# A change to a kernel

A Trainium2 kernel in raw Bass. Each change is traced through the code before it is run; then its result is given, and at the end why.

## The kernel

This version passes the check below. Parts that the changes do not touch are left out, as marked.

~~~python
import numpy as np
import concourse.bass as bass
from concourse import mybir
from contextlib import ExitStack, nullcontext
F32 = mybir.dt.float32
BF16 = mybir.dt.bfloat16
I32 = mybir.dt.int32
U32 = mybir.dt.uint32
U8 = mybir.dt.uint8
ALU = mybir.AluOpType
ACT = mybir.ActivationFunctionType
AX = mybir.AxisListType.X
P = 128
B, S, D = 4, 256, 128
T = B * S
NT = T // P
C = 64
EPS = 1e-5
def idle_matmuls(pe, keep, bank, times):
    for _ in range(times):
        pe.matmul(bank[:, 0:P], keep.identity[:], keep.iota[:], start=True, stop=True)
def clear_banks(pe, keep, banks):
    pe.wait_ge(keep.zero_made, 1)
    for bank in banks:
# ... lines 25 to 28 left out
    for engine in (block.sync, block.scalar, block.vector, block.tensor):
# ... lines 30 to 32 left out
        self.sem, self.n, self.top, self.mark = sem, 0, None, 0
    def add(self, instruction, by=1):
# ... lines 35 to 59 left out
class Scope:
# ... lines 61 to 87 left out
    def psum(self, name, shape, dtype=F32):
        return self.memory.enter_context(self.nc.psum_tensor(f"{self.name}_{name}", shape, dtype))
# ... lines 90 to 98 left out
def entry_tables(nc, keep, bank):
    with Scope(nc, "tables") as s:
        zeroed, identity_made = s.sem("zeroed"), s.sem("identity_made")
        with s.block() as block:
            @block.gpsimd
            def _(pool):
                pool.iota(keep.iota[:], pattern=[[1, P]], base=0, channel_multiplier=0,
                          allow_small_or_imprecise_dtypes=True)
                pool.iota(keep.iota_tiles[:], pattern=[[P, TILES]], base=0, channel_multiplier=0,
                          allow_small_or_imprecise_dtypes=True)
                pool.iota(keep.row[:], pattern=[[1, CHOSEN], [CHOSEN, NT]], base=FIRST_ROW, channel_multiplier=CHOSEN * NT,
                          allow_small_or_imprecise_dtypes=True)
                pool.iota(keep.spare[:], pattern=[[P, TILES]], base=SPARE, channel_multiplier=1,
                          allow_small_or_imprecise_dtypes=True)
                pool.memset(keep.identity[:], 0.0).then_inc(zeroed, 1)
# ... lines 114 to 116 left out
                pool.affine_select(out=keep.identity[:], in_=keep.identity[:], compare_op=ALU.not_equal, fill=1.0,
                                   base=0, pattern=[[-1, P]], channel_multiplier=1).then_inc(identity_made, 1)
            @block.tensor
            def _(pe):
                pe.wait_ge(identity_made, 1)
                idle_matmuls(pe, keep, bank, 7)
# ... lines 123 to 144 left out
        self.keep = keep
# ... lines 146 to 207 left out
        self.keep, self.w, self.scale, self.scores_rhs, self.values_rhs = keep, w, scale, scores_rhs, values_rhs
# ... lines 209 to 223 left out
        w, cols, before = self.w, slice(p * P, (p + 1) * P), self.kv_before[p]
# ... lines 225 to 361 left out
def latent_attention(nc, keep, name, scores_rhs, values_rhs, score_bias, rows, query, query_scale, alone, load_ahead, tables_ahead,
                     table_gate, route_of):
    heads, pairs, width, ring = 16, 8, 18, 3
    with Scope(nc, name) as s:
# ... lines 366 to 372 left out
        ps_scores = s.psum("ps_scores", [P, 2, heads, C])
        ps_turned = s.psum("ps_turned", [P, 2, 4, P])
        ps_out, ps_more = s.psum("ps_out", [P, 512]), s.psum("ps_more", [P, 512])
        parts = [slice(0, 2), slice(2, 4), slice(4, 8)]
        part_of = [0, 0, 1, 1, 2, 2, 2, 2]
        turned = [ps_turned[:, n].rearrange("p c k -> p (c k)") for n in range(2)]
        xn_banks, q_banks = [turned[0], turned[1], ps_more], [ps_out, turned[0], turned[1]]
# ... lines 380 to 382 left out
        sem = {n: s.sem(n) for n in names}
# ... lines 384 to 387 left out
        route = route_of(s, [v[:].rearrange("p t k -> p (t k)") for v in (xn_t, xn, q_t)],
                         (free[0], ps_more), (free[1], free[2]), *turned)
        def x_done(t):
            return sem["x_done"], t + 1
        with s.block() as block:
# ... lines 393 to 419 left out
            def _(pe):
                def turn_xn(n):
                    tiles = range(NT)[parts[n]]
                    pe.wait_ge(sem["xn_ready"], tiles[-1] + 1)
                    for c, t in enumerate(tiles):
                        mm = pe.transpose(xn_banks[n][:, c * P:(c + 1) * P], xn[:, t, :], keep.identity[:])
# ... lines 426 to 443 left out
                def turn_probs(t):
                    pe.wait_ge(sem["exp_done"], (alone + 1) * (t + 1))
                    for half in range(2):
# ... lines 447 to 450 left out
                        for p in range(4 * half, 4 * half + 4):
                            mm = pe.transpose(ps_turned[:, half, p % 4, :],
                                              e[:, t % ring, 2 * p:2 * p + 2, :].rearrange("p h k -> p (h k)"),
                                              keep.identity[:])
# ... lines 455 to 474 left out
                def turn_back(t):
# ... lines 476 to 480 left out
                    for n in range(2):
                        mm = pe.transpose(back[:, n * P:(n + 1) * P], out_t[:, t % 2, n, :], keep.identity[:])
# ... lines 483 to 520 left out
                idle_matmuls(pe, keep, route.idle, 3)
# ... lines 522 to 638 left out
def wide_attention(nc, keep, name, shared, ps, ops, gate, norm, e, alone, load_ahead, next_heads=None, lora_read=None,
                   route_of=None):
    heads, pairs, ring = 16, 8, 3
    with Scope(nc, name) as s:
# ... lines 643 to 652 left out
        sem = {n: s.sem(n) for n in names}
# ... lines 654 to 656 left out
        with s.block() as block:
# ... lines 658 to 680 left out
            def _(pe):
# ... lines 682 to 695 left out
                def turn_probs(t):
                    pe.wait_ge(sem["probs_ready"], t + 1)
                    for half in range(2):
# ... lines 699 to 702 left out
                        for p in range(4 * half, 4 * half + 4):
                            mm = pe.transpose(ps_turned[:, half, p % 4, :],
                                              e[:, t % ring, 2 * p:2 * p + 2, :].rearrange("p h k -> p (h k)"),
                                              keep.identity[:])
# ... lines 707 to 755 left out
                if route:
# ... lines 757 to 764 left out
                    idle_matmuls(pe, keep, route.idle, 3)
# ... lines 766 to 885 left out
RING = 8
class Routes:
    def __init__(self, nc, s, name, placed, placed_in_earlier=(), weighed=True):
# ... lines 889 to 892 left out
        self.scatters_after = [self.scatters_before[u] + scatters(placed, u) for u in range(RING)]
        self.scattered_by = [self.scatters_before[j % RING] + scatters(placed, j % RING, j) for j in range(TILES)]
        self.placed, self.late, self.weighed = placed, len(placed), weighed
        self.slot_weight = s.sb(f"{name}_slot_weight", [P, NT, 2]) if weighed else None
# ... lines 897 to 899 left out
        self.tokens = nc.dram_tensor(f"{name}_tokens", [T, D + 2 if weighed else D], F32, kind="Internal").ap()
# ... lines 901 to 921 left out
class RouteTables:
    def __init__(self, nc, s):
        self.before, self.ones = s.sb("before", [P, P], BF16), s.sb("ones", [P, P], BF16)
# ... lines 925 to 928 left out
    def gpsimd(self, pool, keep):
        pool.memset(self.ones[:], 1.0).then_inc(self.set, 1)
        pool.memset(self.lower[:], 1.0).then_inc(self.set, 1)
        pool.tensor_scalar(self.place[:], keep.iota[:], CENTRE, None, ALU.add).then_inc(self.made, 1)
# ... lines 933 to 941 left out
class Route:
    groups = ((0, 4), (4, 6), (6, 8))
    units = ((0, 3), (3, 5), (5, 6), (6, 7), (7, 8))
    def __init__(self, s, nc, keep, routes, router_t, gate, weighted, regions, turned, scored, counts, order):
        self.keep, self.routes, self.router_t, self.gate, self.weighted = keep, routes, router_t, gate, weighted
        self.turned, self.scored, self.counts, self.order, self.idle = turned, scored, counts, order, turned[0]
# ... lines 948 to 972 left out
        self.sem = {n: s.sem("route_" + n) for n in names}
        self.steps = Tally(self.sem["steps"])
        self.router_at = scored[0][:, 0:EXPERTS]
    def prepare(self, pool):
        made = self.sem["prepared"]
        pool.tensor_scalar(self.centring, self.keep.identity[:], -1.0 / P, None, ALU.add).then_inc(made, 1)
# ... lines 979 to 991 left out
    def turn(self, pe, n, ready):
# ... lines 993 to 995 left out
        for t in range(first, end):
            pe.wait_ge(*ready(t))
            mm = pe.transpose(self.turned[n % 2][:, (t - first) * P:(t - first + 1) * P], self.keep.x[:, t, :], self.keep.identity[:])
        mm.then_inc(self.sem["x_turned"], 1)
    def keep_turned(self, act, n):
        first, end = self.units[n]
        act.wait_ge(self.sem["x_turned"], n + 1)
        act.activation(self.xt[:, first:end, :].rearrange("p t k -> p (t k)"), self.turned[n % 2][:, 0:(end - first) * P], ACT.Copy)            .then_inc(self.sem["x_kept"], 1)
# ... lines 1004 to 1023 left out
    def choose(self, dve, g):
# ... lines 1025 to 1035 left out
        steps.add(dve.tensor_tensor(self.chosen[:, :, of, :],
                                    self.keep.iota[:, None, None, 0:EXPERTS].to_broadcast([P, CHOSEN, end - first, EXPERTS]),
# ... lines 1038 to 1060 left out
    def sync(self, sp):
        routes, sem = self.routes, self.sem
# ... lines 1063 to 1071 left out
        if routes.weighed:
# ... lines 1073 to 1079 left out
        sem, weight = self.sem, self.routes.weight
# ... lines 1081 to 1126 left out
    def list_rows(self, pe, idle):
        idle_matmuls(pe, self.keep, self.idle, idle)
# ... lines 1129 to 1134 left out
    def number(self, dve):
        keep, routes, steps, tables = self.keep, self.routes, self.steps, self.keep.route_tables
# ... lines 1137 to 1153 left out
        slots = self.slot_f.rearrange("p k t -> p (k t)")[:, :, None].to_broadcast([P, n, 8])
        then(dve.tensor_scalar(self.start, slots, ROUNDING, ROUNDING, ALU.add, ALU.subtract))
        then(dve.tensor_tensor(self.within, slots, self.start, ALU.subtract))
# ... lines 1157 to 1171 left out
        then(dve.tensor_tensor(self.past, keep.iota[:, 0:TILES, None].to_broadcast([P, TILES, EXPERTS - 1]),
# ... lines 1173 to 1185 left out
def move_tiles(pool, keep, sem, routes, slots, results, lag, beside=None):
    def scatter(j):
        u = j % RING
        pool.wait_ge(sem["result_kept"], j + 1)
        pool.indirect_dma_start(routes.results, bass.IndirectOffsetOnAxis(ap=routes.row_of[:, j:j + 1], axis=0),
                                results[:, u, :], None).then_inc(keep.scattered[u], 16)
    scattered = [j for j in range(TILES) if j not in routes.placed]
    for j in range(TILES):
        u = j % RING
        if j >= RING:
            pool.wait_ge(sem["weighed" if routes.weighed else "turned"], j - RING + 1)
            if routes.weighed:
                pool.wait_ge(sem["turned"], j - RING + 1)
            pool.wait_ge(keep.gathered[u], routes.gathers_before[u] + 16 * (j // RING))
        pool.indirect_dma_start(slots[:, u, :], None, routes.tokens,
# ... lines 1201 to 1213 left out
def wait_result_free(engine, keep, sem, routes, j):
    if j < RING:
        return
    if j - RING in routes.placed:
        engine.wait_ge(sem["placed"], routes.placed.index(j - RING) + 1)
    else:
        engine.wait_ge(keep.scattered[j % RING], routes.scattered_by[j])
def gelu_experts(nc, keep, name, routes, w, b1, b2, conv_weights, taps, load_ahead, next_operands, combine):
# ... lines 1222 to 1224 left out
    with Scope(nc, name) as s:
        slots, slots_t = s.sb("slots", [P, RING, D]), s.sb("slots_t", [P, 2, P])
# ... lines 1227 to 1229 left out
        ps = s.psum("ps", [P, 6, 512])
# ... lines 1231 to 1234 left out
        late_tiles = list(routes.placed)
        row_of, second = s.sb("row_of", [P, late]), s.sb("second", [P, late])
        second_i, onehot = s.sb("second_i", [P, late], U32), s.sb("onehot", [P, late, NT, P])
        distance = s.sb("distance", [P, late, NT])
        ps_x, ps_y = ps[:, 0], ps[:, 1]
        ps_1, ps_2 = [ps[:, 2], ps[:, 3]], [ps[:, 4], ps[:, 5]]
        names = ["turned", "slots_kept", "own1_kept", "own2_kept", "hidden1_made", "act1_done", "hidden2_made", "act2_done",
                 "result_made", "result_kept", "slot_steps", "onehot_made"]
        sem = {n: s.sem(n) for n in names}
        with s.block() as block:
            @block.gpsimd
            def _(pool):
# ... lines 1247 to 1249 left out
                move_tiles(pool, keep, sem, routes, slots, results, 8, beside)
            block.sync(load_ahead)
            @block.tensor
            def _(pe):
                def turn_slots(j, u, round, first=False):
                    pe.wait_ge(keep.gathered[u], 16 * (round + 1) + routes.gathers_before[u])
                    if not first:
                        pe.wait_ge(sem["slots_kept"], j)
                    pe.transpose(ps_x[:, 0:P], slots[:, u, :], keep.identity[:]).then_inc(sem["turned"], 1)
                def layer1(j, u, first=False):
                    pe.wait_ge(sem["slots_kept"], j + 1)
# ... lines 1261 to 1263 left out
                    for c in range(chunks):
                        mm = pe.matmul(ps_1[u][:, c * P:(c + 1) * P], own1[:, u, c, :], slots_t[:, u, :],
# ... lines 1266 to 1277 left out
                def layer3(j, u, e, first=False):
                    pe.wait_ge(sem["act2_done"], chunks * (j + 1))
                    if not first:
                        pe.wait_ge(sem["result_kept"], j)
                    for c in range(chunks):
                        mm = pe.matmul(ps_y[:, 0:D], act2[:, u, c, :],
                                       w3[:, bass.ds(e, 1), c, :].rearrange("d a h -> d (a h)"),
                                       start=(c == 0), stop=(c == chunks - 1))
                    mm.then_inc(sem["result_made"], 1)
                idle_matmuls(pe, keep, ps_y, 14)
# ... lines 1288 to 1314 left out
                for n, late_tile in enumerate(late_tiles):
                    pe.wait_ge(sem["onehot_made"], n + 1)
                    pe.wait_ge(sem["result_kept"], late_tile + 1)
                    for t in range(NT):
                        mm = pe.matmul(combine.late[t // 4][:, (t % 4) * D:(t % 4 + 1) * D], onehot[:, n, t, :],
# ... lines 1320 to 1323 left out
                idle_matmuls(pe, keep, ps_x, 18)
            @block.scalar
            def _(act):
# ... lines 1327 to 1336 left out
                def gelu2(j, u, first=False):
                    gelu(j, u, sem["hidden2_made"], sem["result_made"], ps_2, act2, b2, sem["act2_done"], first)
# ... lines 1339 to 1350 left out
            def _(dve):
                def own_weights(j, u, first=False):
                    e = expert_index(dve, routes, j)
                    if not first:
                        dve.wait_ge(sem["hidden1_made"], j - 1)
                    dve.tensor_copy(own1[:, u], w1[:, bass.ds(e, 1), :].rearrange("d a (c h) -> d (a c) h", h=P))\
                        .then_inc(sem["own1_kept"], 1)
                    if not first:
                        dve.wait_ge(sem["hidden2_made"], j - 1)
                    dve.tensor_copy(own2[:, u], w2[:, bass.ds(e, 1), :, :].rearrange("d a c h -> d (a c) h"))\
                        .then_inc(sem["own2_kept"], 1)
                def keep_slots(j, u, first=False):
                    dve.wait_ge(sem["turned"], j + 1)
                    if not first:
                        dve.wait_ge(sem["hidden1_made"], j - 1)
                    dve.tensor_copy(slots_t[:, u, :], ps_x[:, 0:P]).then_inc(sem["slots_kept"], 1)
                def keep_result(j, u):
                    e = expert_index(dve, routes, j)
                    dve.wait_ge(sem["result_made"], j + 1)
                    wait_result_free(dve, keep, sem, routes, j)
                    dve.tensor_tensor(results[:, u, :], ps_y[:, 0:D],
                                      b3[:, bass.ds(e, 1), :].rearrange("p a d -> p (a d)"), ALU.add)\
                        .then_inc(sem["result_kept"], 1)
                steps = Tally(sem["slot_steps"])
                def late_distances():
                    first = late_tiles[0]
                    steps.add(dve.tensor_copy(row_of[:], routes.row_of[:, first:TILES]))
                    steps.add(dve.tensor_scalar(second_i[:], routes.row_of[:, first:TILES], 1, None, ALU.bitwise_and))
                    steps.wait(dve)
                    steps.add(dve.tensor_copy(second[:], second_i[:]))
                    steps.wait(dve)
                    steps.add(dve.tensor_tensor(second[:], row_of[:], second[:], ALU.add))
                    steps.wait(dve)
                    steps.add(dve.tensor_scalar(row_of[:], second[:], 0.5 / NT, -1.0 / NT, ALU.mult, ALU.add))
                    steps.wait(dve)
                    for n in range(late):
                        steps.add(dve.tensor_scalar(distance[:, n, :], keep.iota_tiles[:, 0:NT], -1.0 / (NT * P),
                                                    row_of[:, n:n + 1], ALU.mult, ALU.add))
                    steps.wait(dve)
                def mark(n):
                    dve.tensor_tensor(onehot[:, n], keep.iota[:, None, :].to_broadcast([P, NT, P]),
                                      distance[:, n, :, None].to_broadcast([P, NT, P]), ALU.is_equal)\
                        .then_inc(sem["onehot_made"], 1)
                dve.wait_ge(w.loaded, 80)
                own_weights(0, 0, True)
                keep_slots(0, 0, True)
                own_weights(1, 1, True)
                keep_slots(1, 1, True)
                keep_slots(2, 0)
                for j in range(1, TILES - 2):
                    own_weights(j + 1, (j + 1) % 2)
                    keep_slots(j + 2, j % 2)
                    if j >= 2:
                        keep_result(j - 2, (j - 2) % RING)
                    kernels.vector(dve, j)
                    latent.vector(dve, j)
                    if j == 3:
                        late_distances()
                    if 5 <= j < 5 + late:
                        mark(j - 5)
                j = TILES - 2
                own_weights(j + 1, 0)
                for n in range(j - 2, TILES):
                    if n > j - 2:
                        latent.spread_keys(dve, n - j + 1)
                    if n == j:
                        latent.spread_keys(dve, B - 1)
                    if n == j - 1:
                        latent.finish_values(dve)
                    keep_result(n, n % RING)
def gated_experts(nc, keep, name, routes, w_in, w_out, loaded, loads, combine, beside_results=None):
    width = w_in.shape[2] // 2
    chunks, late = width // P, routes.late
    banks = 2 * width // 512
    with Scope(nc, name) as s:
        slots, slots_t = s.sb("slots", [P, RING, D + 2]), s.sb("slots_t", [P, 2, P])
        own, gated = s.sb("own", [P, 2, 2 * chunks, P]), s.sb("gated", [P, 2, chunks, P])
        results = s.sb("results", [P, RING, D])
        second_i, second = s.sb("second_i", [P, TILES], U32), s.sb("second", [P, TILES])
        row_f, token_f = s.sb("row_f", [P, TILES]), s.sb("token_f", [P, TILES])
        slot_gain, distance = s.sb("slot_gain", [P, RING]), s.sb("distance", [P, late, NT])
# ... lines 1432 to 1443 stand in the diff
        with s.block() as block:
            @block.gpsimd
            def _(pool):
                move_tiles(pool, keep, sem, routes, slots, results, 7)
            @block.tensor
            def _(pe):
                def turn_slots(j):
                    if j >= TILES:
# ... lines 1452 to 1460 stand in the diff
                    pe.wait_ge(sem["slots_kept"], j + 1)
                    pe.wait_ge(sem["own_kept"], j + 1)
                    if j >= 2:
                        pe.wait_ge(sem["gated_ready"], j - 1)
                    for c in range(2 * chunks):
                        mm = pe.matmul(ps_in[:, j % 2, c * P:(c + 1) * P], own[:, j % 2, c, :], slots_t[:, j % 2, :],
                                       start=True, stop=True)
                    mm.then_inc(sem["in_made"], 1)
                def down(j, e):
                    pe.wait_ge(sem["gated_ready"], j + 1)
                    if j >= 2:
                        pe.wait_ge(sem["result_kept"], j - 1)
                    for c in range(chunks):
                        mm = pe.matmul(ps_y[:, j % 2, 0:D], gated[:, j % 2, c, :],
                                       w_out[:, bass.ds(e, 1), c, :].rearrange("d a h -> d (a h)"),
                                       start=(c == 0), stop=(c == chunks - 1))
                    mm.then_inc(sem["result_made"], 1)
                def clear_late():
                    clear_banks(pe, keep, combine.late)
                def place(n, banks=range(2)):
                    j = late_tiles[n]
                    if banks[0] == 0:
                        pe.wait_ge(sem["onehot_made"], n + 1)
                        pe.wait_ge(sem["result_kept"], j + 1)
                    for bank in banks:
                        for t in range(4 * bank, 4 * bank + 4):
                            mm = pe.matmul(combine.late[bank][:, (t % 4) * D:(t % 4 + 1) * D], onehot[:, n, t, :],
                                           results[:, j % RING, :], start=False, stop=(n == late - 1),
                                           skip_group_check=True)
                        if n == late - 1:
                            mm.then_inc(combine.late_made, 1)
                        elif bank:
                            mm.then_inc(sem["placed"], 1)
                def beside(j):
                    if due and late_tiles[due[0][0]] <= j - 2:
# ... lines 1496 to 1503 stand in the diff
                turn_slots(0)
                up(0)
                turn_slots(1)
                if own_late_banks:
                    clear_late()
                for j in range(TILES):
                    up(j + 1)
                    if own_late_banks:
                        beside(j)
                    turn_slots(j + 2)
                    down(j, e)
                    if j + 1 < TILES:
                        e = expert_index(pe, routes, j + 1)
                if not own_late_banks:
                    pe.wait_ge(sem["gated_ready"], late_tiles[0] + 1)
                    clear_late()
                for n, bank in sorted(due, key=lambda d: (late_tiles[d[0]] > TILES - 3, d[1], d[0])):
                    place(n, (bank,))
            @block.scalar
            def _(act):
                def own_weights(j):
                    if j >= TILES:
                        return
                    e = expert_index(act, routes, j)
                    if j >= 2:
                        act.wait_ge(sem["in_made"], j - 1)
                    act.activation(own[:, j % 2].rearrange("d c h -> d (c h)"),
                                   w_in[:, bass.ds(e, 1), :].rearrange("d a h -> d (a h)"), ACT.Copy)\
                        .then_inc(sem["own_kept"], 1)
                def silu(j):
                    act.wait_ge(sem["in_made"], j + 1)
                    if j >= 2:
                        act.wait_ge(sem["result_made"], j - 1)
                    act.activation(gated[:, j % 2].rearrange("p c k -> p (c k)"), ps_in[:, j % 2, 0:width], ACT.Silu)\
                        .then_inc(sem["silu_done"], 1)
                act.wait_ge(loaded, loads)
                own_weights(0)
                own_weights(1)
                for j in range(TILES):
                    silu(j)
                    own_weights(j + 2)
            @block.vector
            def _(dve):
                def keep_slots(j):
                    if j >= TILES:
                        return
# ... lines 1550 to 1556 stand in the diff
                    dve.scalar_tensor_tensor(out=slot_gain[:, u:u + 1], in0=slots[:, u, D + 1:D + 2],
                                             scalar=second[:, j:j + 1], in1=slots[:, u, D:D + 1], op0=ALU.mult,
                                             op1=ALU.add).then_inc(sem["weighed"], 1)
                def multiply(j):
                    dve.wait_ge(sem["silu_done"], j + 1)
                    dve.tensor_tensor(gated[:, j % 2].rearrange("p c k -> p (c k)"),
                                      gated[:, j % 2].rearrange("p c k -> p (c k)"), ps_in[:, j % 2, width:2 * width],
                                      ALU.mult).then_inc(sem["gated_ready"], 1)
                def keep_result(j):
                    dve.wait_ge(sem["result_made"], j + 1)
                    wait_result_free(dve, keep, sem, routes, j)
                    dve.wait_ge(sem["weighed"], j + 1)
                    dve.tensor_scalar(results[:, j % RING, :], ps_y[:, j % 2, 0:D], slot_gain[:, j % RING:j % RING + 1],
                                      None, ALU.mult).then_inc(sem["result_kept"], 1)
                steps = Tally(sem["slot_steps"])
                def late_distances():
                    steps.add(dve.tensor_copy(row_f[:], routes.row_of[:]))
                    steps.wait(dve)
                    steps.add(dve.tensor_tensor(token_f[:], row_f[:], second[:], ALU.add))
                    steps.wait(dve)
                    steps.add(dve.tensor_scalar(row_f[:], token_f[:], 0.5 / NT, -1.0 / NT, ALU.mult, ALU.add))
                    steps.wait(dve)
                    for n, j in enumerate(late_tiles):
                        steps.add(dve.tensor_scalar(distance[:, n, :], keep.iota_tiles[:, 0:NT], -1.0 / (NT * P),
# ... lines 1581 to 1587 stand in the diff
                steps.wait(dve)
                steps.add(dve.tensor_copy(second[:], second_i[:]))
                steps.wait(dve)
                late_distances()
                keep_slots(0)
                keep_slots(1)
                multiply(0)
                keep_slots(2)
                for j in range(1, TILES):
                    multiply(j)
                    keep_result(j - 1)
                    if beside_results and j >= 8:
                        beside_results(dve, j - 8)
                    keep_slots(j + 2)
                    if j in marked_before:
                        mark(marked_before[j])
                keep_result(TILES - 1)
class Combine:
    def __init__(self, keep, s, routes, out=None):
        self.keep, self.routes, self.out = keep, routes, out
        self.mine = s.sb("mine", [P, NT, CHOSEN, D])
        self.loaded = [s.sem(f"loaded{b}") for b in range(B)]
        self.added, self.stored, self.done = s.sem("added"), s.sem("stored"), s.sem("done")
    def load(self, sp, chosen=range(B)):
        for u in range(RING):
            sp.wait_ge(self.keep.scattered[u], self.routes.scatters_after[u])
        rows = self.routes.results[FIRST_ROW:SPARE, :].rearrange("(p t k) d -> p t (k d)", k=CHOSEN, p=P)
        mine = self.mine[:].rearrange("p t k d -> p t (k d)")
        for b in chosen:
            sp.dma_start(mine[:, 2 * b:2 * b + 2, :], rows[:, 2 * b:2 * b + 2, :]).then_inc(self.loaded[b], 16)
    def add(self, block, rows=None):
        x = self.keep.x
        def add_equal(dve):
            for b in range(B):
                dve.wait_ge(self.loaded[b], 16)
                dve.tensor_tensor(self.mine[:, 2 * b:2 * b + 2, 0, :], self.mine[:, 2 * b:2 * b + 2, 0, :],
                                  self.mine[:, 2 * b:2 * b + 2, 1, :], ALU.add).then_inc(self.added, 1)
            for b in range(B):
                dve.wait_ge(self.added, b + 1)
                scaled(dve, b, self.mine[:, 2 * b:2 * b + 2, 0, :], self.added)
            for b in range(B):
                dve.wait_ge(self.late_made, 1 + b // 2)
                dve.wait_ge(self.added, B + b + 1)
                scaled(dve, b, late_rows(b), self.done)
                if b:
                    weighted_stats(dve, b - 1)
            weighted_stats(dve, B - 1)
        def late_rows(b):
            return self.late[b // 2][:, (b % 2) * 2 * D:(b % 2 + 1) * 2 * D].rearrange("p (t d) -> p t d", d=D)
        def scaled(dve, b, what, done):
            dve.scalar_tensor_tensor(out=x[:, 2 * b:2 * b + 2, :], in0=what, scalar=self.routes.weight[:, 0, 0:1],
                                     in1=x[:, 2 * b:2 * b + 2, :], op0=ALU.mult, op1=ALU.add).then_inc(done, 1)
        def add_last(dve):
            for k in range(CHOSEN):
                for b in range(B):
                    if k == 0:
                        dve.wait_ge(self.loaded[b], 16)
                    else:
                        dve.wait_ge(self.added, b + 1)
                    dve.tensor_tensor(x[:, 2 * b:2 * b + 2, :], x[:, 2 * b:2 * b + 2, :],
                                      self.mine[:, 2 * b:2 * b + 2, k, :], ALU.add).then_inc(self.added, 1)
            for n in range(B):
                dve.wait_ge(self.late_made, 1 + n // 2)
                dve.wait_ge(self.added, B + n + 1)
                dve.tensor_tensor(x[:, 2 * n:2 * n + 2, :], x[:, 2 * n:2 * n + 2, :], late_rows(n), ALU.add)\
                    .then_inc(self.done, 1)
        def add_weighted(dve):
            for k in range(CHOSEN):
                for b in range(B):
                    if k == 0:
                        dve.wait_ge(self.loaded[b], 16)
                    else:
                        dve.wait_ge(self.added, b + 1)
                    dve.tensor_tensor(x[:, 2 * b:2 * b + 2, :], x[:, 2 * b:2 * b + 2, :],
                                      self.mine[:, 2 * b:2 * b + 2, k, :], ALU.add).then_inc(self.added, 1)
            for n in range(B):
                dve.wait_ge(self.late_made, 1 + n // 2)
                dve.wait_ge(self.added, B + n + 1)
                dve.tensor_tensor(x[:, 2 * n:2 * n + 2, :], x[:, 2 * n:2 * n + 2, :],
                                  self.late[n // 2][:, (n % 2) * 2 * D:(n % 2 + 1) * 2 * D].rearrange("p (t d) -> p t d", d=D),
# ... lines 1668 to 1679 left out
        def _(dve):
            if self.out is not None:
                add_last(dve)
            elif self.routes.weighed:
# ... lines 1684 to 1729 left out
class ConvKernels:
    def __init__(self, s, keep, w, taps):
        heads, wide, inner = 16, 2 * D, 64
        self.keep, self.w, self.taps = keep, w, taps
# ... lines 1734 to 1743 left out
        self.ps = s.psum("ps_kernels", [P, 2, 512])
# ... lines 1745 to 1749 left out
        self.sem = {n: s.sem("k_" + n) for n in names}
        self.steps = Tally(self.sem["eh_steps"])
    def gpsimd(self, pool, n):
        sem, ones = self.sem, self.ones
# ... lines 1754 to 1768 left out
    def tensor(self, pe, j):
        heads, wide, inner = 16, 2 * D, 64
        sem, w, ps, keep, eh = self.sem, self.w, self.ps, self.keep, self.eh
# ... lines 1772 to 1777 left out
        if j == 4:
            pe.wait_ge(sem["eh_ready"], 1)
            for c in range(2):
                for u in range(2):
                    mm = pe.transpose(ps[:, 1, (2 * c + u) * P:(2 * c + u + 1) * P], eh[:, u, c * P:(c + 1) * P],
                                      keep.identity[:])
# ... lines 1784 to 1813 left out
        if j == 14:
            pe.wait_ge(sem["kp_ready"], 1)
            pe.transpose(ps[:, 1, 0:B], self.kp[:], keep.identity[0:B, 0:B]).then_inc(sem["kp_turned"], 1)
# ... lines 1817 to 1819 left out
        if j == 18:
            pe.wait_ge(sem["k_ready"], 1)
            for b in range(B):
                mm = pe.matmul(ps[:, b // 2, (b % 2) * 256:(b % 2) * 256 + heads * TAPS],
                               keep.identity[0:B, b:b + 1].to_broadcast([B, P]),
# ... lines 1825 to 1827 left out
        inner, sem = 64, self.sem
# ... lines 1829 to 1847 left out
        sem, w, ps, eh, aw, kp, kernels, steps = self.sem, self.w, self.ps, self.eh, self.aw, self.kp, self.softmaxed, self.steps
# ... lines 1849 to 1930 left out
def conv_attention_any_mask(nc, a, keep, name, taps, gate, rows):
    heads, wide = 16, 8
    scale = float(wide) ** -0.5
    with Scope(nc, name) as s:
        ps = s.psum("ps", [P, 8, 512])
# ... lines 1936 to 1949 left out
        names = ["loaded", "mask_loaded", "tables", "tables_done", "q_made", "q_kept", "v_kept", "k_ready",
                 "spread", "scores_made", "scored_ready", "kernel_steps", "kernel_ready", "conv_made", "biased", "topped",
                 "exp_done", "turned", "turned_kept", "mixed_made", "inverted", "band_made", "mixed_ready", "mixed_turned",
                 "mixed_kept", "out_made", "changed", "x_done"]
        sem = {n: s.sem(n) for n in names}
        with s.block() as block:
# ... lines 1956 to 1988 left out
            def _(pe):
                with pe.If(keep.flags["pe"] > 0):
                    norm.tensor(pe)
                    for free in ("conv_made", "turned", "mixed_made"):
# ... lines 1993 to 1995 left out
                    with pe.Fori(0, B) as b:
# ... lines 1997 to 2002 left out
                        for u in range(2):
                            mm = pe.transpose(ps[:, 4, u * D:(u + 1) * D], e[:, 0, u * P:(u + 1) * P], keep.identity[:])
                        mm.then_inc(sem["q_made"], 1)
                        with pe.Fori(0, heads) as h:
# ... lines 2007 to 2026 left out
                            for u in range(2):
                                for j in range(2):
                                    mm = pe.transpose(ps[:, 7, (2 * u + j) * P:(2 * u + j + 1) * P],
                                                      e[:, u, j * P:(j + 1) * P], keep.identity[:])
                            mm.then_inc(sem["turned"], 1)
# ... lines 2032 to 2038 left out
                        for u in range(2):
                            mm = pe.transpose(ps[:, 2, u * P:(u + 1) * P], mixed[:, u, :], keep.identity[:])
# ... lines 2041 to 2057 left out
            def _(dve):
                with dve.If(keep.flags["dve"] > 0):
# ... lines 2060 to 2071 left out
                    with dve.Fori(0, B) as b:
# ... lines 2073 to 2082 left out
                        with dve.Fori(0, heads) as h:
# ... lines 2084 to 2104 left out
                            dve.wait_ge(sem["turned"], n + 1)
# ... lines 2106 to 2109 left out
                            dve.wait_ge(sem["turned"], n + 2)
# ... lines 2111 to 2135 left out
        sem = {n: s.sem(n) for n in names}
# ... lines 2137 to 2181 left out
class CausalTables:
    def __init__(self, s, keep, weights, taps):
        heads, wide, R, G, Q = HEADS, WIDE, ROW_BLOCKS, GROUPS, QUADRANT
        self.keep, self.weights, self.taps = keep, weights, taps
# ... lines 2186 to 2215 left out
    def gpsimd_masks(self, pool):
# ... lines 2217 to 2220 left out
        steps.add(pool.iota(self.place_i[:], pattern=[[0, R]], base=0, channel_multiplier=1))
# ... lines 2222 to 2239 left out
        pool.tensor_copy(self.identity_bf[:], self.keep.identity[:]).then_inc(self.tables_made, 1)
# ... lines 2241 to 2253 left out
    def vector(self, dve, n):
# ... lines 2255 to 2275 left out
        if n in (2, 3):
            dve.wait_ge(made, 5)
            for c in range(2 * n - 4, 2 * n - 2):
                dve.tensor_scalar(self.below_bf[:, c, :], self.keep.iota[:], self.bound[:, 0, c:c + 1], -1e30, ALU.is_ge,
                                  ALU.mult).then_inc(made, 1)
                dve.tensor_scalar(self.above_bf[:, c, :], self.keep.iota[:], self.bound[:, 1, c:c + 1], -1e30, ALU.is_le,
# ... lines 2282 to 2290 left out
def conv_attention_causal(nc, a, keep, name, scores_rhs, w, tables, gate, rows, combine, route_of,
# ... lines 2292 to 2298 left out
    with Scope(nc, name) as s:
        ps = s.psum("ps", [P, 8, 512])
# ... lines 2301 to 2324 left out
        sem = {n: s.sem(n) for n in names}
# ... lines 2326 to 2347 left out
        with s.block() as block:
# ... lines 2349 to 2383 left out
            def _(pe):
                with pe.If(keep.flags["pe"] < 1):
                    for b in range(B):
                        idle_matmuls(pe, keep, ps[:, 6], 4)
                        pe.wait_ge(combine.done, b + 1)
                    idle_matmuls(pe, keep, ps[:, 6], 4)
# ... lines 2390 to 2394 left out
                    for n, (what, at, which, _) in enumerate(jobs):
# ... lines 2396 to 2416 left out
                        elif what == "turn":
                            if at >= 4:
                                idle_matmuls(pe, keep, bank(n), 3)
                            pe.wait_ge(*read_of("rows", at))
                            pe.wait_ge(*read_of("ahead", at // 4))
                            for g in range(G):
                                mm = pe.transpose(bank(n)[:, g * P:(g + 1) * P],
                                                  q_rows[:, at, G * g:G * (g + 1), :].rearrange("p r d -> p (r d)"),
                                                  keep.identity[:])
# ... lines 2426 to 2434 left out
                        else:
                            pe.wait_ge(*read_of("near", 0))
                            for t in range(2):
                                mm = pe.transpose(bank(n)[:, t * P:(t + 1) * P], near_t[:, t * P:(t + 1) * P], keep.identity[:])
# ... lines 2439 to 2447 left out
                    def turn_centred(m):
                        pe.wait_ge(sem["topped"], m + 1)
                        for g in range(G):
                            mm = pe.transpose(ps[:, 7, g * P:(g + 1) * P],
                                              q_rows[:, m, G * g:G * (g + 1), :].rearrange("p r d -> p (r d)"),
                                              keep.identity[:])
                        mm.then_inc(sem["misc_made"], 1)
                    def turn_mixed(m):
                        pe.wait_ge(sem["mixed_ready"], m + 1)
                        pe.transpose(ps[:, 7, 0:P], mixed[:, m % 2, :], keep.identity[:]).then_inc(sem["misc_made"], 1)
# ... lines 2458 to 2517 left out
                    def turn_back(unit):
# ... lines 2519 to 2522 left out
                        for g in range(G):
                            mm = pe.transpose(ps[:, 6, g * P:(g + 1) * P], out_t[:, m % 2, g, :], keep.identity[:])
                        mm.then_inc(sem["back_made"], 1)
                    scores(0)
                    idle_matmuls(pe, keep, ps[:, 6], 8)
# ... lines 2528 to 2530 left out
                    idle_matmuls(pe, keep, ps[:, 6], 8)
# ... lines 2532 to 2573 left out
                idle_matmuls(pe, keep, route.idle, 3)
# ... lines 2575 to 2790 left out
class Keep:
    def __init__(self, nc, s):
        self.x = s.sb("x", [P, NT, D])
        self.ctx_t = s.sb("ctx_t", [P, B * C])
        self.identity = s.sb("identity", [P, P])
        self.gates = s.sb("gates", [P, 2 * B])
        self.neg_half, self.zero_bf = s.sb("neg_half", [P, 16]), s.sb("zero_bf", [P, 1], BF16)
        self.iota = s.sb("iota", [P, P])
# ... lines 2799 to 2806 left out
        self.routes = [Routes(nc, s, "ffn1", PLACED1, weighed=False), Routes(nc, s, "ffn2", PLACED2, (PLACED1,)),
# ... lines 2808 to 2831 left out
        self.keep, self.w, self.scale, self.gate, self.ps, self.ps_free = keep, w, scale, gate, ps, ps_free
# ... lines 2833 to 2839 left out
        self.sem = {n: s.sem("l_" + n) for n in names}
    def gpsimd(self, pool, n):
        sem, head_mask, wide = self.sem, self.head_mask, self.wide
# ... lines 2843 to 2854 left out
        sem, values_rhs, wide = self.sem, self.values_rhs, self.wide
# ... lines 2856 to 2873 left out
        sem, ps = self.sem, self.ps
# ... lines 2875 to 2884 left out
        sem, wide = self.sem, self.wide
# ... lines 2886 to 2899 left out
        sem = self.sem
# ... lines 2901 to 2910 left out
        sem = self.sem
# ... lines 2912 to 2918 left out
class Normed:
    def __init__(self, s, keep, bank_a, bank_b, xt=None, rows=None, xn=None, lift=0.0):
        self.keep, self.banks, self.padded, self.lift = keep, (bank_a, bank_b), xt is not None, lift
# ... lines 2922 to 2938 left out
    def turn_half(self, pe, half):
        for t in range(4 * half, 4 * half + 4):
            pe.wait_ge(self.xn_ready, t + 1)
            mm = pe.transpose(self.banks[half][:, (t % 4) * P:(t % 4 + 1) * P], self.xn[:, t, :],
                              self.keep.identity[:])
# ... lines 2944 to 2969 left out
def lora_and_keys(nc, keep, name, ps, w, gate, ops, next_norm, room, warm):
    with Scope(nc, name) as s:
# ... lines 2972 to 2981 left out
        sem = {n: s.sem(n) for n in names}
        with s.block() as block:
# ... lines 2984 to 2991 left out
            def _(pe):
                def even(b):
                    if b:
                        pe.wait_ge(sem["own_made"], 8 * b)
                    for j in range(8):
                        mm = pe.matmul(ps[:, j // 4, (j % 4) * D:(j % 4 + 1) * D],
                                       keep.identity[:, 1 + 2 * j:2 + 2 * j].to_broadcast([P, P]),
# ... lines 2999 to 3157 left out
def program(nc, a, out):
    with Scope(nc, "keep") as s:
        keep = Keep(nc, s)
# ... lines 3161 to 3167 left out
        with Scope(nc, "experts1") as own:
            w = GeluWeights(own)
            with Scope(nc, "heads1") as early:
# ... lines 3171 to 3182 left out
                with Scope(nc, "attention0") as q:
# ... lines 3184 to 3191 left out
                    with Together(nc), Scope(nc, "entry") as own0:
                        ps = own0.psum("ps", [P, 8, 512])
# ... lines 3194 to 3201 left out
                with Scope(nc, "attention1") as q:
# ... lines 3203 to 3211 left out
                    with Together(nc), Scope(nc, "second") as own1:
                        ps = own1.psum("ps", [P, 8, 512])
# ... lines 3214 to 3318 left out
~~~

## The check

Each version is built for the chip and then run in the instruction-level simulator with its race detector on. The run must end, and the outputs must be finite and agree with the reference within bounds. A version can fail by a data race, a semaphore race, a deadlock, NaN or inf, wrong values, a read of memory that it has not written, or a refusal by the build. The simulator fills memory that was never written with NaN and refuses most reads of bytes that still belong to an earlier tile. The race detector takes semaphore waits and drains, with what follows from them, as order. Queue order serves between TensorE's matmuls and transposes, except in the row-tile case below; on another engine it does not order a compute instruction's write after an earlier compute instruction's read, whatever the distance. It also counts as data races, when nothing orders them, two engines on one PSUM bank and 32-partition quadrant, reads included; two matmuls from different row tiles of one tiling mode into one bank and quadrant; and two Pool instructions in which different Q7 cores both read or both write the same 16 partitions, the cores being counted from each operand's start partition. A wait on an engine's compute instruction covers its earlier compute instructions. Most reads of SBUF or PSUM bytes last written under another tensor's name are refused, padding included.

## Change 1, to the kernel above

~~~diff
--- before.py
+++ after.py
@@ -1432,12 +1432,13 @@
         onehot = s.sb("onehot", [P, late, NT, P])
         late_tiles = list(routes.placed)
         ps_in = s.psum("ps_in", [P, 2, banks * 512])
-        ps_x, ps_y = s.psum("ps_x", [P, 2, 512]), s.psum("ps_y", [P, 2, 512])
+        ps_x, ps_y = s.psum("ps_x", [P, 512]), s.psum("ps_y", [P, 2, 512])
+        iota = s.psum("iota", [P, 512])[:, 0:P]
         own_late_banks = 2 * width < 1024
         flat = s.psum("ps_late", [P, 2 * 512])[:] if own_late_banks else ps_in[:, late_tiles[0] % 2]
         combine.late = [flat[:, 512 * n:512 * n + 512] for n in range(2)]
         combine.late_made = s.sem("late_made")
-        names = ["weighed", "slot_steps", "onehot_made", "turned", "slots_kept", "own_kept", "in_made", "silu_done", "gated_ready", "result_made", "result_kept", "placed"]
+        names = ["weighed", "slot_steps", "onehot_made", "turned", "slots_kept", "own_kept", "in_made", "silu_done", "gated_ready", "result_made", "result_kept", "placed", "iota_made"]
         sem = {n: s.sem(n) for n in names}
         marked_before = {max(1, j - 4): n for n, j in enumerate(late_tiles)}
         assert len(marked_before) == late
@@ -1452,9 +1453,9 @@
                         return
                     u = j % RING
                     pe.wait_ge(keep.gathered[u], 16 * (j // RING + 1) + routes.gathers_before[u])
-                    if j >= 2:
-                        pe.wait_ge(sem["slots_kept"], j - 1)
-                    pe.transpose(ps_x[:, j % 2, 0:P], slots[:, u, 0:D], keep.identity[:]).then_inc(sem["turned"], 1)
+                    if j:
+                        pe.wait_ge(sem["slots_kept"], j)
+                    pe.transpose(ps_x[:, 0:P], slots[:, u, 0:D], keep.identity[:]).then_inc(sem["turned"], 1)
                 def up(j):
                     if j >= TILES:
                         return
@@ -1496,8 +1497,9 @@
                         n, bank = due.pop(0)
                         place(n, (bank,))
                     else:
-                        idle_matmuls(pe, keep, ps_x[:, j % 2], 2)
+                        idle_matmuls(pe, keep, ps_y[:, (j + 1) % 2, P:2 * P], 2)
                 due = [(n, bank) for n in range(late) for bank in range(2)]
+                pe.matmul(iota, keep.identity[:], keep.iota[:], start=True, stop=True).then_inc(sem["iota_made"], 1)
                 idle_matmuls(pe, keep, ps_y[:, 0], 14)
                 pe.wait_ge(loaded, loads)
                 e = expert_index(pe, routes, 0)
@@ -1550,7 +1552,7 @@
                     dve.wait_ge(sem["turned"], j + 1)
                     if j >= 2:
                         dve.wait_ge(sem["in_made"], j - 1)
-                    dve.tensor_copy(slots_t[:, j % 2, :], ps_x[:, j % 2, 0:P]).then_inc(sem["slots_kept"], 1)
+                    dve.tensor_copy(slots_t[:, j % 2, :], ps_x[:, 0:P]).then_inc(sem["slots_kept"], 1)
                     u = j % RING
                     if j >= RING:
                         dve.wait_ge(sem["result_kept"], j - RING + 1)
@@ -1581,7 +1583,8 @@
                                                     row_f[:, j:j + 1], ALU.mult, ALU.add))
                 def mark(n):
                     steps.wait(dve)
-                    dve.tensor_tensor(onehot[:, n], keep.iota[:, None, :].to_broadcast([P, NT, P]),
+                    dve.wait_ge(sem["iota_made"], 1)
+                    dve.tensor_tensor(onehot[:, n], iota[:, None, :].to_broadcast([P, NT, P]),
                                       distance[:, n, :, None].to_broadcast([P, NT, P]), ALU.is_equal)\
                         .then_inc(sem["onehot_made"], 1)
                 steps.add(dve.tensor_scalar(second_i[:], routes.row_of[:], 1, None, ALU.bitwise_and))
~~~

### Trace

1. The hunks, in order.
 - Allocation: `ps_x` shrinks from `[P, 2, 512]` to `[P, 512]`. A new PSUM tensor `iota` (`[P, 512]`, sliced `0:P`) appears, and semaphore `iota_made` is added.
 - `turn_slots`: the wait becomes `slots_kept >= j` for j ≥ 1, and the transpose goes to the single `ps_x` bank.
 - `beside`: the idle matmuls move from `ps_x[:, j % 2]` to `ps_y[:, (j + 1) % 2, P:2 * P]`. One matmul into `iota` with `iota_made` is added before the 14 idle ones.
 - `keep_slots`: the copy reads `ps_x[:, 0:P]`.
 - `mark`: a wait on `iota_made` is added, and the first operand moves from SBUF `keep.iota` to PSUM `iota`.

2. Space. A `[P, 512]` fp32 tensor is 2048 bytes per partition, one bank. Before, `ps_x` took 2 banks. Now `ps_x` and `iota` take 1 + 1, so the bank total is unchanged. With 2·width = 512 the sum is `ps_in` 2 + `ps_x` 1 + `iota` 1 + `ps_y` 2 + `ps_late` 2 = 8. With 2·width = 1024 it is 4 + 1 + 1 + 2 = 8. The space fits as it did.

3. The `iota` producer. `pe.matmul(iota, keep.identity[:], keep.iota[:], start=True, stop=True)` computes identity.T @ iota. Each output is one product by 1.0 plus zeros, with integers 0 to 127, so the values needed by `ALU.is_equal` survive. `start=True` makes the write an overwrite rather than an accumulation. Nothing printed writes that bank again in this scope: the idle matmuls use `ps_y`, and the transposes use `ps_x`.

4. The `iota` consumer. `mark` executes `dve.wait_ge(sem["iota_made"], 1)` before its `tensor_tensor`. The increment is attached to the matmul itself, which the Trainium skill's page "PSUM — Partial Sum Buffer" requires of a completion signal. That page also allows a VectorE instruction only one tensor input from PSUM. Here `iota` is in PSUM and `distance` comes from `s.sb("distance", ...)`, so the pair is legal. The output `onehot` is in SBUF. The one increment reaches 1 and stays there, so every later `mark` passes.

5. Can the single `ps_x` bank deadlock?
 - Tensor side: `turn_slots(0)` does not wait on `slots_kept`. `up(0)` needs `slots_kept` 1, from `keep_slots(0)`, which needs `turned` 1. `turn_slots(1)` needs `slots_kept` 1, already satisfied.
 - Trip j = 0: `up(1)` needs `slots_kept` 2, from `keep_slots(1)`, after `turned` 2. Then `turn_slots(2)` needs 2, satisfied.
 - Middle trip j = 10: `up(11)` waits for 12, and `turn_slots(12)` waits for 12, so nothing new is waited for.
 - At the end, `turn_slots(TILES)` and beyond return at `if j >= TILES`.
 The new wait is always met by the `up` before it, so there is no cycle here.

6. Is the single `ps_x` bank free of conflict? The DVE copy of tile j runs after `dve.wait_ge(sem["turned"], j + 1)`. The next writer, `turn_slots(j + 1)`, waits `slots_kept >= j + 1`, which is the completion of that copy. Write and read therefore alternate strictly. With the idle matmuls gone from `ps_x`, no third access remains.

7. The idle matmuls in `beside(j)`. They run in the trip after `up(j + 1)` and before `down(j)`, when no late tile is due. The bank is (j + 1) % 2, which is the same as (j − 1) % 2. That bank was last written by `down(j - 1)`: `mm = pe.matmul(ps_y[:, j % 2, 0:D], ...)`. Its reader is `keep_result(j - 1)`: `dve.tensor_scalar(results[...], ps_y[:, j % 2, 0:D], ...)`. Question: has that read completed when the idle matmuls are issued?

8. Among the waits that the PE has passed by `beside(j)`, from the printed lines, are these.
 - `up(j + 1)`: `slots_kept >= j + 2`, `own_kept >= j + 2`, and for j ≥ 1 `gated_ready >= j`.
 - `down(j - 1)`, for j ≥ 3: `result_kept >= j - 2`.
 The DVE's loop trip j is `multiply(j)`, `keep_result(j - 1)`, `keep_slots(j + 2)`. The awaited `slots_kept` value j + 2 comes from `keep_slots(j + 1)`, in DVE trip j − 1. That covers `keep_result(j - 2)`, but not `keep_result(j - 1)`, which comes one trip later. `gated_ready >= j` is `multiply(j - 1)`, earlier still.

9. Trips by hand.
 - j = 0: bank 1 has no result yet, so there is no conflict.
 - j = 1: bank 0. The PE has issued `down(0)` and passed `up(2)` on `slots_kept` 3 (`keep_slots(2)`, before the DVE loop) and `gated_ready` 1 (`multiply(0)`). The DVE's `keep_result(0)` stands in its trip 1, after `multiply(1)`; it needs `result_made` 1 and reads bank 0. Nothing orders this read with the two idle matmuls into bank 0.
 - j = 3: bank 0. The waits reach `slots_kept` 5, which covers `keep_result(1)`. `keep_result(2)` reads bank 0 and is free to overlap.
 - j = TILES − 1: `up` returns at once, so if the trip idles it has even fewer waits before it.

10. Could the order run the other way, with the idle matmuls certainly before the read? `keep_result(j - 1)` waits only for `result_made >= j`, which `down(j - 1)` gives, and `down(j - 1)` precedes the idle matmuls. Its other waits (`weighed`, `wait_result_free`) come from the vector side or the scatters or placements of older tiles. The preceding `multiply(j)` needs `silu(j)`, which needs `in_made` j + 1 from `up(j)`, likewise before the idle matmuls. None requires them to have completed.

11. Do the columns excuse it? The matmuls use P:2P and the reader 0:D, with D = 128, so the bytes are disjoint. But both are within one 2 KiB bank and cover all 128 partitions. The Trainium skill's PSUM page states that a TensorE write and a VectorE read in one bank and quadrant collide even on disjoint columns, and the check counts that as a data race. The old target, `ps_x[:, j % 2]`, did not have this exposure: `slots_kept >= j + 2` covered its copies.

12. Does `beside` run? It is called under `if own_late_banks:`, true when 2·width < 1024. The widths at the call sites are left out. At j = 1 the due test needs `late_tiles[0] <= -1`, which is false, so the trip idles wherever `own_late_banks` holds.

13. Weighing. The `iota` bank, the single `ps_x` bank and their semaphores hold. The idle matmuls in `ps_y` bank (j + 1) % 2 are unordered with `keep_result(j - 1)` from trip 1 on. The forecast is a data race by PSUM bank conflict, with doubt only over whether an omitted call uses the narrow width.

Verdict before the run: it fails with a data race (chance of passing: 6 in 100).

### Result

The version failed with a data race.

~~~text
PsumBankConflict: PSUM bank conflict (core 0): DVE READ(gated3_ps_y) and the earlier PE WRITE(gated3_ps_y) both use PSUM bank 3, partitions 0-31, and nothing orders them: the earlier instruction is PE instruction #2971 and engine DVE is only synchronized with PE instructions through #2965.
Prior Instruction I-13536 :  PE Matmult out=[dt.float32@gated3_ps_y_set+128:[[1024, 128], [1, 128]]] in=[dt.float32@keep_iota_set:[[128, 128], [1, 128]], dt.float32@keep_identity_set:[[128, 128], [1, 128]]] start_tensor_calc=True stop_tensor_calc=True tile_size=(128, 128) tile_position=(0, 0) 
Current Instruction I-14872 : DVE TensorScalarPtr wait:S[gated3_weighed]>=1 out=[dt.float32@gated3_results_set:[[1024, 128], [1, 128]]] in=[dt.float32@gated3_ps_y_set:[[1024, 128], [1, 128]], dt.float32@gated3_slot_gain_set:[[8, 128], [1, 1]]] op0=AluOpType.mult reverse0=False op1=AluOpType.bypass reverse1=False apply_transpose=False is_tensor_scalar_addr=False is_scalar_tensor_tensor=False is_tensor_tensor_scan=False negate_second_output=False  update:S[gated3_result_kept]++1
~~~

## Trying a fix

Step 9's trip j = 1 is the fault. The `Matmult` at `gated3_ps_y_set+128` is the idle one of `beside(1)`. The `TensorScalarPtr` waiting `gated3_weighed` >= 1 is `keep_result(0)`; its order reaches PE #2965, short of #2971, both in bank 3.

~~~diff
--- before.py
+++ after.py
@@ -1498,5 +1498,5 @@
                         place(n, (bank,))
                     else:
-                        idle_matmuls(pe, keep, ps_y[:, (j + 1) % 2, P:2 * P], 2)
+                        idle_matmuls(pe, keep, ps_x, 2)
                 due = [(n, bank) for n in range(late) for bank in range(2)]
                 pe.matmul(iota, keep.identity[:], keep.iota[:], start=True, stop=True).then_inc(sem["iota_made"], 1)
~~~

Before `beside(j)`, `up(j + 1)` has waited for `slots_kept` j + 2, so `keep_slots(j + 1)` has read `ps_x`. `turn_slots(j + 2)` overwrites it in queue order, and its reader waits for `turned`. In the last trip the earlier wait for `slots_kept` TILES covers the final copy. The `iota` bank stays and no bank is added. A second fault that the first one hid is the remaining risk, judged small. Chance of passing: 93 in 100.

The patched version passed the check.

The run confirms that the patched version passes; it was not run on a chip. The patch cures the fault without adding a wait. It gives up one part of the change, the move of `beside`'s idle matmuls to `ps_y`; the single `ps_x` bank and the PSUM `iota` stay. Step 6's third access to `ps_x` returns, but in order. The run tested these parts only together.

## Why change 1 failed

The deciding rule is the check's: two engines on one PSUM bank and quadrant with nothing between them are a data race, reads included. The old `ps_x[:, j % 2]` was protected by the `slots_kept` wait in `up(j + 1)`, which covers copies out of `ps_x` but not `keep_result(j - 1)`. A run on the chip can go wrong if the accesses overlap: the PSUM skill page reports `PSUM_COLLISION` and wrong data for colliding reads (not run).

The trace in hindsight. The forecast was right. Steps 7 to 10 decided it: they set the idle matmuls against `keep_result(j - 1)` and found no wait that orders the two either way; the message reports the side that step 10 traced. Step 11 supplied the rule on disjoint columns. Step 12 left the width open because the call sites are omitted; the message shows that `beside` idles in `gated3`, which settles it. The single `ps_x` bank and the `iota` matmul of steps 3 to 6 hold in the simulator, since the patched version keeps both.

To carry over. When filler matmuls are moved to another PSUM bank, list every access, read or write, that another engine makes to the same quadrants of that bank, and find what orders it before or after the fillers; disjoint columns do not excuse it.
